# A change to a kernel

A Trainium2 kernel in raw Bass. Each change is traced through the code before it is run; then its result is given, and at the end why.

## The inputs

From the reference program:

~~~python
kernel_name = 'mk_conv_preact_d2_conv_nhwc64_85dc10'
_drawn_inputs = setup_inputs
def setup_inputs(seed: int = 0):
    np.random.seed(seed)
    _w = jnp.asarray
    def _rec_inputs():
        import jax
        import jax.numpy as jnp
        _gk = jax.random.key(seed)
        x = -0.000125 + 0.9999 * jax.random.normal(jax.random.fold_in(_gk, 1), (8, 256, 256, 64), jnp.float32)
        return x
    x = _rec_inputs()
    def _L0_conv_setup():
        import jax, jax.numpy as jnp
        import numpy as np
        MODES = 16
        DIMS = 2
        WIDTH = 64
        key = jax.random.key(seed)
        k1, k2, k3, k4 = jax.random.split(key, 4)
        scale = 1.0 / (np.sqrt(2.0) * WIDTH * WIDTH)
        bound = np.sqrt(1.0 / WIDTH)
        x = jax.random.normal(k1, (8, 256, 256, WIDTH), dtype=jnp.float32)
        conv = scale * jax.random.normal(k2, (2, MODES, MODES, WIDTH, WIDTH), dtype=jnp.float32)
        skip_kernel = jax.random.uniform(k3, (WIDTH, WIDTH), minval=-bound, maxval=bound, dtype=jnp.float32)
        skip_bias = jax.random.uniform(k4, (WIDTH,), minval=-bound, maxval=bound, dtype=jnp.float32)
        return {'x': x, 'conv': conv, 'skip_kernel': skip_kernel, 'skip_bias': skip_bias}
    _L0_conv_all = _L0_conv_setup()
    _L0_conv_in = {k: v for k, v in _L0_conv_all.items() if k in ('conv', 'skip_kernel', 'skip_bias', )}
    del _L0_conv_all
    def _L1_conv_setup():
        import jax, jax.numpy as jnp
        import numpy as np
        def _complex_matmul_2d(a, w):
            wr, wi = (w[..., 0], w[..., 1])
            ar, ai = (jnp.real(a), jnp.imag(a))
            out_r = jnp.einsum('bixy,ioxy->boxy', ar, wr) - jnp.einsum('bixy,ioxy->boxy', ai, wi)
            out_i = jnp.einsum('bixy,ioxy->boxy', ai, wr) + jnp.einsum('bixy,ioxy->boxy', ar, wi)
            return out_r + 1j * out_i
        key = jax.random.key(seed)
        ks = jax.random.split(key, 5)
        B, M, N, C, NM = (16, 256, 256, 64, 32)
        x = jax.random.normal(ks[0], (B, M, N, C), dtype=jnp.float32)
        fw_scale = 1.0 / (C * C) ** 0.5 * 0.5
        fw1 = jax.random.normal(ks[1], (C, C, NM, NM, 2), dtype=jnp.float32) * fw_scale
        fw2 = jax.random.normal(ks[2], (C, C, NM, NM, 2), dtype=jnp.float32) * fw_scale
        W = jax.random.normal(ks[3], (C, C), dtype=jnp.float32) * (1.0 / C ** 0.5)
        b = jnp.zeros((C,), dtype=jnp.float32)
        return {'x': x, 'fw1': fw1, 'fw2': fw2, 'W': W, 'b': b}
    _L1_conv_all = _L1_conv_setup()
    _L1_conv_in = {k: v for k, v in _L1_conv_all.items() if k in ('fw1', 'fw2', 'W', 'b', )}
    del _L1_conv_all
    return {
        "x": x,
        "L0_conv_conv": _L0_conv_in["conv"],
        "L0_conv_skip_kernel": _L0_conv_in["skip_kernel"],
        "L0_conv_skip_bias": _L0_conv_in["skip_bias"],
        "L1_conv_fw1": _L1_conv_in["fw1"],
        "L1_conv_fw2": _L1_conv_in["fw2"],
        "L1_conv_W": _L1_conv_in["W"],
        "L1_conv_b": _L1_conv_in["b"],
    }
def setup_inputs(seed=0):
    import zlib
    import numpy as np
    out = dict(_drawn_inputs(seed))
    spreads = {'L1_conv_b': (0.0, 0.1)}
    factors = {'L0_conv_conv': 200.0, 'L1_conv_fw1': 200.0, 'L1_conv_fw2': 200.0, 'L1_conv_W': 200.0}
    for name, (base, spread) in spreads.items():
        noise = np.random.default_rng([zlib.crc32(name.encode()), seed]).standard_normal(out[name].shape)
        drawn = base * np.exp(spread * noise) if base else spread * noise
        out[name] = jnp.asarray(drawn.astype(out[name].dtype))
    for name, factor in factors.items():
        out[name] = (out[name] * factor).astype(out[name].dtype)
    return out
~~~

## The kernel

This version passes the check below. Parts that the changes do not touch are left out, as marked.

~~~python
from contextlib import ExitStack
import numpy as np
import concourse.bass as bass
from concourse import mybir
F32 = mybir.dt.float32
F16 = mybir.dt.float16
ALU = mybir.AluOpType
ACT = mybir.ActivationFunctionType
AX = mybir.AxisListType
N = 256
C = 64
P = 128
HALVES = N // P
K0 = 16
K1 = 32
EPS = 1e-5
CW = 16
# ... lines 18 to 24 stand in the diff
    def sb(self, name, shape, dt=F32):
        return self.stack.enter_context(self.nc.sbuf_tensor(name, shape, dt))
    def ps(self, name, shape, dt=F32):
        return self.stack.enter_context(self.nc.psum_tensor(name, shape, dt))
    def sem(self, name):
        return self.stack.enter_context(self.nc.semaphore(name))
    def __enter__(self):
        return self
    def __exit__(self, *e):
        return self.stack.__exit__(*e)
def load_constants(nc, pairs):
    with Memory(nc) as m:
        landed = m.sem("constants_landed")
        with nc.Block() as block:
            @block.sync
            def _(sp):
                for dst, src in pairs:
                    sp.dma_start(dst, src).then_inc(landed, 16)
                sp.wait_ge(landed, 16 * len(pairs))
def pass_1(nc, B, x, modes_x, gram, rows_dft, cols_dft, eye):
    with Memory(nc) as m:
        stage = [[m.sb(f"stage{s}_{i}", [P, CW, C]) for i in range(QUADS)] for s in range(2)]
        parts = [m.sb(f"parts{s}", [P, QUADS, CW, 2 * C], F16) for s in range(2)]
        rows = [m.sb(f"rows{i}", [P, C, P]) for i in range(2)]
        turned = m.sb("rows_turned", [P, P, C])
        modes = m.sb("modes", [P, K1 // 2, 2 * K1])
        row_ps = [m.ps(f"row_ps{i}", [P, ROW_W, C]) for i in range(2)]
        gram_ps = m.ps("gram_ps", [P, 512])
        turn_ps = [m.ps(f"turn_ps{i}", [P, TURN_C, P]) for i in range(2)]
        mode_ps = [m.ps(f"mode_ps{i}", [P, K1 // 4, 2 * K1]) for i in range(2)]
        landed = [[m.sem(f"stage_landed{s}_{i}") for i in range(QUADS)] for s in range(2)]
# ... lines 56 to 72 left out
        def images(eng, image):
            image(0, 0, False, False)
            with eng.Fori(0, (B - 2) // 2) as n:
# ... lines 76 to 79 left out
        def _(sp):
            with sp.Fori(0, B) as b:
                for t in range(STEPS):
                    for i in range(QUADS):
                        hh, blk = divmod(i, 2)
                        sp.wait_ge(low, (b * STEPS + t) * QUADS + i + 1)
                        sp.dma_start(
                            stage[t % 2][i][:, :, :],
                            x[bass.ds(b, 1), hh * P:(hh + 1) * P, blk * P + t * CW:blk * P + (t + 1) * CW, :]
                            .rearrange("o h w c -> h (o w) c")).then_inc(landed[t % 2][i], 16)
# ... lines 90 to 92 left out
        def _(act):
            def split(b, t, i):
                act.wait_ge(landed[t % 2][i], 16 * (b * (STEPS // 2) + t // 2 + 1))
                if i == 0:
                    act.wait_ge(parts_used, b * STEPS + t + 1)
                nc.scalar.activation(parts[t % 2][:, i, :, 0:C], stage[t % 2][i][:, :, :], ACT.Copy).then_inc(high, 1)
            def take_rows(b, parity, t, lag):
# ... lines 100 to 103 left out
                nc.scalar.activation(rows[parity][:, :, j:j + ROW_W], row_ps[0][:, :, :].rearrange("p w c -> p c w"),
                                     ACT.Copy).then_inc(rows_taken[0], 1)
            def take_turn(b, s):
# ... lines 107 to 110 left out
                nc.scalar.activation(turned[:, :, c:c + TURN_C], turn_ps[0][:, :, :].rearrange("p c n -> p n c"),
                                     ACT.Copy).then_inc(turn_taken[0], 1)
            def take_modes(b):
                act.wait_ge(modes_ready, 2 * b + 2)
                act.wait_ge(modes_stored, 32 * b + 1)
                nc.scalar.activation(modes[:, 0:K1 // 4, :], mode_ps[0][:, :, :], ACT.Copy,
                                     scale=1 / 256).then_inc(modes_taken, 1)
            def store_modes(b, last):
                act.wait_ge(modes_taken, 2 * b + 4)
                for q in range(2):
                    dst = modes_x[b:b + 1] if last else modes_x[bass.ds(b, 1), :, :, :, :]
# ... lines 122 to 143 left out
            act.sem_inc(modes_stored, 1)
# ... lines 145 to 153 left out
        def _(dve):
            dve.sem_inc(low, 2 * QUADS)
            dve.sem_inc(gram_taken, 1)
            dve.sem_inc(modes_taken, 2)
            for i in range(2):
                dve.sem_inc(rows_taken[i], 1)
                dve.sem_inc(turn_taken[i], 1)
            dve.sem_inc(parts_used, 2)
            dve.sem_inc(modes_ready, 1)
# ... lines 163 to 167 left out
            def take_rows(b, parity, t, lag):
# ... lines 169 to 172 left out
                nc.vector.tensor_copy(rows[parity][:, :, j:j + ROW_W],
# ... lines 174 to 181 left out
            def take_gram(b):
                dve.wait_ge(parts_used, (b + 1) * STEPS + 2)
                nc.vector.tensor_copy(gram[:, bass.ds(b, 1), :].rearrange("p o c -> p (o c)"),
# ... lines 185 to 218 left out
        def _(pe):
# ... lines 220 to 247 left out
            def turn(b, parity, s):
# ... lines 249 to 251 left out
                for i in range(2):
                    pe.wait_ge(turn_taken[i], b * TURN_STEPS + s + 1)
                    for c in range(TURN_C):
                        last = nc.tensor.transpose(turn_ps[i][:, c, :],
                                                   rows[parity][:, (2 * s + i) * TURN_C + c, :], eye[:, :])
                    last.then_inc(turn_ready, 1)
            def columns(b, s):
# ... lines 259 to 261 left out
                for kp in range(s * KP_STEP, (s + 1) * KP_STEP):
                    i, j = divmod(kp, KP // 2)
# ... lines 264 to 266 left out
                    for blk in range(2):
                        for ri in range(2):
                            at = blk * C + ri * K1 + 2 * kp
                            last = nc.tensor.matmul(mode_ps[i][:, j, :],
                                                    turned[:, at:at + 2, :].rearrange("p k c -> p (k c)"),
# ... lines 272 to 274 left out
                        last.then_inc(modes_ready, 1)
            def image(b, parity, lag, last):
                for t in range(STEPS):
                    for half in range(2):
                        row_products(b, t, half)
                        gram_products(b, t, half)
                        s = 2 * t + half
                        if lag and s < TURN_STEPS:
                            turn(b - 1, 1 - parity, s)
                        elif lag:
                            columns(b - 1, s - TURN_STEPS)
            pe.sem_inc(turn_ready, 2 * TURN_STEPS)
            images(pe, image)
            for s in range(TURN_STEPS):
                turn(B - 1, 1, s)
            for s in range(HALF_STEPS - TURN_STEPS):
# ... lines 291 to 298 stand in the diff
    MB = 32
    XB = 8
    xm = x1_modes
    with Memory(nc) as m:
        products = m.sb("products", [P, B, C])
        scratch = m.sb("scratch", [P, B, C])
        sums = m.sb("sums", [P, 2, B])
        means = m.sb("means", [P, 2, B])
        var = m.sb("var", [P, B])
        std = m.sb("std", [P, B])
        rstd = m.sb("rstd", [P, B])
        shift = m.sb("shift", [P, B])
        A = m.sb("A", [P, B, C])
        const = m.sb("const", [C, B])
        mixed_in = m.sb("mixed_in", [P, MODES, 2, B])
        weights = [fw_first[:, :, :, :].rearrange("p o x y -> p (o x y)")[:, i * MC * C:(i + 1) * MC * C]
                   .rearrange("p (m o) -> p m o", o=C) for i in range(2)]
        S = m.sb("S", [C, 2, K0, B, K0])
# ... lines 317 to 322 left out
        zeros = m.sb("zeros", [B * (K1 - K0), (ROWS - COS_0) * C], F16)
        ps_products = m.ps("ps_products", [P, 512])
        ps_small = m.ps("ps_small", [P, 512])
        ps_mix = [m.ps(f"ps_mix{i}", [P, 512]) for i in range(2)]
        ps_apply = [m.ps(f"ps_apply{i}", [P, 512]) for i in range(2)]
        ps_plane = [m.ps(f"ps_plane{i}", [P, XB, C]) for i in range(2)]
        modes_landed = m.sem("modes_landed")
        fw_landed = m.sem("fw_first_landed")
# ... lines 331 to 355 left out
        zeroed = m.sem("plane_zeroed")
        zeros_stored = m.sem("zeros_stored")
# ... lines 358 to 362 left out
        BANKS = MODES // MB
        PIECES = 4 * B
        def piece(t):
            b, q = divmod(t, 4)
            return xm[0:C, b, :, :, :].rearrange("c x r y -> c (x r y)")[:, q * 512:(q + 1) * 512]
        def pieces_of(bank):
            return range(bank * PIECES // BANKS, (bank + 1) * PIECES // BANKS)
        def plane_slots(t):
            plane, q = divmod(t, K0 // XB)
            return [plane_parts[:, plane, part, q * XB:(q + 1) * XB, :] for part in range(2)]
        @block.sync
        def _(sp):
            for b in range(B):
                sp.dma_start(xm[0:C, b, :, :, :], modes_x[b]).then_inc(modes_landed, 16)
                sp.dma_start(xm[C:, b, 0:K0, :, :], modes_x[b, :, 0:K0]).then_inc(modes_landed, 16)
            for k in range(MODES // MC):
                if k >= 2:
                    sp.wait_ge(mix_ready, (k - 1) * MC // MB)
                for r in range(2):
                    sp.dma_start(
                        weights[k % 2][r * C:(r + 1) * C, :, :],
                        w["conv"][r].rearrange("x y i o -> i (x y) o")[:, k * MC:(k + 1) * MC, :],
# ... lines 385 to 391 stand in the diff
                    for part in range(2):
                        sp.dma_start(planes_d[:, part, g, 0:K0, row:row + K0 - first, :].rearrange("b y k c -> b y (k c)"),
                                     plane_parts[:, plane, part, first:, :].rearrange("p k c -> p (k c)"),
                                     ).then_inc(planes_stored, 16)
            for b in range(B):
                sp.wait_ge(x1_ready[b % 2], b // 2 + 1)
                sp.dma_start(xm[C:2 * C, b, :, :, :], xm[0:C, b, :, :, :]).then_inc(x1_copied, 16)
            sp.wait_ge(x1_copied, 16 * B)
            sp.wait_ge(planes_stored, 16 * 8)
            sp.wait_ge(fw_landed, 32)
        @block.gpsimd
        def _(pool):
            nc.gpsimd.memset(zeros[:, :], 0.0).then_inc(zeroed, 1)
            pool.wait_ge(zeroed, 1)
            for d, other in ((slice(0, C), 1), (slice(C, P), 0)):
                nc.gpsimd.memset(apply[d, :, :, :, other], 0.0).then_inc(zeroed, 1)
            pool.wait_ge(zeroed, 3)
            for part in range(2):
                for g in range(2):
                    pool.dma_start(planes_d[:, part, g, K0:K1, COS_0:ROWS, :].rearrange("b y k c -> b y (k c)"),
                                   zeros[:, :]).then_inc(zeros_stored, 16)
# ... lines 413 to 416 left out
            pool.wait_ge(zeros_stored, 16 * 4)
        @block.scalar
        def _(act):
            for n in range(2):
                act.wait_ge(var_ready, n + 1)
                nc.scalar.activation(std[0:P >> n, :], var[0:P >> n, :], ACT.Sqrt).then_inc(std_ready, 1)
                if n == 1:
                    act.wait_ge(centered, 1)
                    for b in range(1, B, 2):
                        v = xm[0:C, b, :, :, :].rearrange("p x r y -> p (x r y)")
                        nc.scalar.activation(v, v, ACT.Copy, scale=rstd[0:C, b:b + 1]).then_inc(x1_ready[1], 1)
                    break
                def high(t):
                    nc.scalar.activation(xm_parts[t % 2][:, 0, :], piece(t), ACT.Copy, scale=1 / 16).then_inc(xm_high, 1)
# ... lines 431 to 433 left out
                for t in range(PIECES):
                    act.wait_ge(U_ready, t + 1)
                    nc.scalar.activation(piece(t), ps_apply[t % 2][0:C, :], ACT.Copy).then_inc(U_taken, 1)
                    if t + 2 < PIECES:
                        high(t + 2)
                for t in range(6):
# ... lines 440 to 442 left out
                    for dst in (plane_slots(t)[0], planes[t % 2][:, :, :]):
                        nc.scalar.activation(dst, ps_plane[t % 2][0:B * K0, :, :], ACT.Copy).then_inc(plane_taken, 1)
        @block.vector
        def _(dve):
            count = [0]
            def step(ins):
# ... lines 449 to 451 left out
            def norm(n, rows):
                dve.wait_ge(means_ready, n + 1)
                step(nc.vector.tensor_copy(means[0:rows, :, :].rearrange("p s b -> p (s b)"), ps_small[0:rows, 0:2 * B]))
                step(nc.vector.tensor_tensor(var[0:rows, :], means[0:rows, 0, :], means[0:rows, 0, :], ALU.mult))
                step(nc.vector.tensor_tensor(var[0:rows, :], means[0:rows, 1, :], var[0:rows, :], ALU.subtract))
                nc.vector.tensor_scalar(var[0:rows, :], var[0:rows, :], 0.0, EPS, ALU.max, ALU.add).then_inc(var_ready, 1)
                dve.wait_ge(std_ready, n + 1)
                step(nc.vector.reciprocal(rstd[0:rows, :], std[0:rows, :]))
                step(nc.vector.tensor_tensor(std[0:rows, :], rstd[0:rows, :], rstd[0:rows, :], ALU.mult))
                step(nc.vector.tensor_tensor(std[0:rows, :], std[0:rows, :], var[0:rows, :], ALU.mult))
                step(nc.vector.tensor_scalar(std[0:rows, :], std[0:rows, :], -0.5, 1.5, ALU.mult, ALU.add))
                step(nc.vector.tensor_tensor(rstd[0:rows, :], rstd[0:rows, :], std[0:rows, :], ALU.mult))
                nc.vector.scalar_tensor_tensor(out=shift[0:rows, :], in0=means[0:rows, 0, :], scalar=-1.0,
                                               in1=rstd[0:rows, :], op0=ALU.mult, op1=ALU.mult).then_inc(shift_ready, 1)
                dve.wait_ge(shift_ready, n + 1)
            dve.wait_ge(products_ready, 1)
            step(nc.vector.tensor_copy(products[:, :, :].rearrange("p b c -> p (b c)"), ps_products[:, 0:B * C]))
            for b in range(B):
                ins = nc.vector.tensor_tensor(scratch[:, b, :], products[:, b, :], w["eye_twice"][:, :], ALU.mult)
            step(ins)
            step(nc.vector.tensor_reduce(sums[:, 1, :], scratch[:, :, :], AX.X, ALU.add))
            step(nc.vector.tensor_scalar(sums[:, 1, :], sums[:, 1, :], 1 / N / N, None, ALU.mult))
# ... lines 474 to 476 left out
            for b in range(B):
                ins = nc.vector.scalar_tensor_tensor(out=A[:, b, :], in0=w["skip"][:, :], scalar=rstd[:, b:b + 1],
                                                     in1=w["eye_twice"][:, :], op0=ALU.mult, op1=ALU.add)
            ins.then_inc(A_ready, 1)
            for b in range(B):
                for d in range(2):
                    rows = slice(d * C, (d + 1) * C)
                    for r in range(2):
                        src = xm[rows, b, 0:K0, r if d == 0 else 1 - r, 0:K0]
                        dst = mixed_in[rows, :, r, b].rearrange("p (x y) -> p x y", x=K0)
                        nc.vector.tensor_scalar(dst, src, rstd[rows, b:b + 1], -1.0 if (d, r) == (1, 0) else 1.0,
                                                ALU.mult, ALU.mult)
            dve.wait_ge(const_ready, 1)
            step(nc.vector.tensor_scalar(const[:, :], ps_small[0:C, 64:64 + B], w["skip_bias"][:, 0:1], float(N),
                                         ALU.add, ALU.mult))
            for d in range(2):
                rows = slice(d * C, (d + 1) * C)
                ins = nc.vector.scalar_tensor_tensor(out=mixed_in[rows, 0, d, :], in0=shift[rows, :], scalar=float(N),
                                                     in1=mixed_in[rows, 0, d, :], op0=ALU.mult, op1=ALU.add)
                step(ins)
            dve.sem_inc(input_ready, 1)
            halves = [slice(0, C), slice(C, P)]
            for j, d in enumerate(halves):
                ins = nc.vector.tensor_scalar(apply[d, :, 0, :, j], A[d, :, :], 16.0, None, ALU.mult)
            step(ins)
# ... lines 502 to 508 left out
            for t in range(BANKS):
# ... lines 510 to 522 left out
            dve.wait_ge(mix_taken, BANKS)
            step(nc.vector.tensor_tensor(S[:, 0, 0, :, 0], S[:, 0, 0, :, 0], const[:, :], ALU.add))
            dve.sem_inc(S_ready, 1)
            def flat(t):
                return t[:, :, :, :, :].rearrange("p r x b y -> p (r x b y)")
            step(nc.vector.tensor_copy(S_weighted[:, :, :, :, 0], S[:, :, :, :, 0]))
            step(nc.vector.tensor_scalar(flat(S_real), flat(S_weighted), 0.5, None, ALU.mult))
            nc.vector.tensor_copy(S_real[:, 0, 0, :, 0], S[:, 0, 0, :, 0])
            step(nc.vector.memset(S_real[:, 1, 0, :, 0], 0.0))
            dve.wait_ge(U_taken, 4 * B)
            for b in range(B):
                for r in range(2):
                    ins = nc.vector.tensor_tensor(xm[0:C, b, 0:K0, r, 0:K0], xm[0:C, b, 0:K0, r, 0:K0],
                                                  S_real[:, r, :, b, :], ALU.add)
            step(ins)
            for b in range(B):
                for r in range(2):
                    ins = nc.vector.scalar_tensor_tensor(out=S_real[:, r, :, b, :], in0=xm[0:C, b, 0:K0, r, 0:K0],
                                                         scalar=2.0, in1=S_real[:, r, :, b, :], op0=ALU.mult,
                                                         op1=ALU.subtract)
            step(ins)
            step(nc.vector.tensor_tensor(flat(S_real), flat(S_real), flat(S_weighted), ALU.mult))
            step(nc.vector.tensor_reduce(cross_sum[:, :], S_real[:, :, :, :, :].rearrange("p r x b y -> p b (r x) y"),
                                         AX.XY, ALU.add))
            dve.wait_ge(square_ready, 1)
            step(nc.vector.tensor_tensor(cross_sum[:, :], cross_sum[:, :], ps_small[0:C, 128:128 + B], ALU.add))
# ... lines 549 to 558 left out
        def _(pe):
# ... lines 560 to 586 left out
            for t in range(BANKS):
# ... lines 588 to 592 left out
                for j in range(MB):
                    mode = t * MB + j
                    last = nc.tensor.matmul(ps_mix[t % 2][0:C, j * 2 * B:(j + 1) * 2 * B],
                                            weights[k % 2][:, mode % MC, :],
# ... lines 597 to 608 left out
            last.then_inc(square_ready, 1)
            pe.wait_ge(S_ready, 1)
            for t in range(6):
                plane, q = divmod(t, K0 // XB)
                if t >= 2:
                    pe.wait_ge(plane_taken, 2 * (t - 1))
                r, eye = ((0, "eye"), (1, "eye"), (0, "minus_eye"))[plane]
                for x in range(XB):
                    last = nc.tensor.matmul(ps_plane[t % 2][0:B * K0, x, :],
                                            S[:, r, q * XB + x, :, :].rearrange("c b y -> c (b y)"), w[eye][0:C, 0:C],
                                            start=True, stop=True)
                last.then_inc(plane_ready, 1)
            pe.wait_ge(sums_ready, 3)
            nc.tensor.matmul(ps_small[0:C, 0:2 * B], w["pair_mean"][0:C, 0:C], sums[0:C, :, :].rearrange("p s b -> p (s b)"),
                             start=True, stop=True).then_inc(means_ready, 1)
def mixing_1(nc, B, x1_modes, fw, fw_first, mixed):
# ... lines 625 to 742 stand in the diff
    STEP = 3
    STEPS = 2 * Q // STEP
    LOADS = 4
    STORES = 11
    with Memory(nc) as m:
        raw = [m.sb(f"raw{i}", [P, 2, 2, Q, C, 2]) for i in range(2)]
        T = [m.sb(f"T{f}", [P, Q, 2, C]) for f in range(2)]
        GH = [m.sb(f"GH{i}", [P, Q, 2, 2, C]) for i in range(2)]
        turned = [m.sb(f"turned{i}", [P, STEP, P]) for i in range(2)]
        out = [m.sb(f"project_out{i}", [P, 2, 2, 2, Q, C], F16) for i in range(2)]
        ps_turn = [m.ps(f"ps_turn{i}", [P, STEP, P]) for i in range(2)]
        ps_out = [m.ps(f"ps_out{i}", [P, STEP, 2, C]) for i in range(4)]
        cleared = m.sem("raw_cleared")
        landed = [m.sem(f"raw_landed{i}") for i in range(2)]
        combined = m.sem("combined")
        summed = m.sem("summed")
# ... lines 759 to 763 left out
        stored = [m.sem(f"planes_stored{i}") for i in range(2)]
        block = m.stack.enter_context(nc.Block())
        def out_slots(b, s):
            h, q = divmod(s * STEP, Q)
            return [out[b % 2][:, h, part, :, q:q + STEP, :] for part in range(2)]
        @block.sync
        def _(sp):
            def load(b):
                v = raw[b % 2]
                for f in range(2):
                    src = mixed[f, b].rearrange("r x y q w -> (x y) r (q w)")
                    sp.dma_start(v[:, f, :, 0:Q - 1, :, :].rearrange("p r k o w -> p r (k o w)"),
                                 src[0:P]).then_inc(landed[b % 2], 16)
                    sp.dma_start(v[0:K1, f, :, Q - 1, :, :].rearrange("p r o w -> p r (o w)"),
                                 src[P:, :, 0:2 * C]).then_inc(landed[b % 2], 16)
            for b in range(min(B, 2)):
                sp.wait_ge(cleared, b + 1)
                load(b)
            for b in range(B):
                if b + 2 < B:
                    sp.wait_ge(combined, 4 * (b + 1))
                    load(b + 2)
# ... lines 786 to 798 left out
                for rows, src in stores:
                    sp.dma_start(rows, src).then_inc(stored[b % 2], 16)
            for i in range(min(B, 2)):
                sp.wait_ge(stored[i], 16 * STORES * ((B - i + 1) // 2))
        @block.vector
        def _(dve):
            def combine(b):
                dve.wait_ge(landed[b % 2], 16 * LOADS * (b // 2 + 1))
# ... lines 807 to 843 left out
        def _(pe):
            def turn(n):
                b, s = divmod(n, STEPS)
# ... lines 847 to 850 left out
                for j in range(STEP):
                    h, q = divmod(s * STEP + j, Q)
# ... lines 853 to 872 left out
        def _(act):
            def take_turn(n):
# ... lines 875 to 877 left out
                nc.scalar.activation(turned[n % 2][:, :, :], ps_turn[n % 2][:, :, :], ACT.Copy).then_inc(turn_taken, 1)
            take_turn(0)
            for n in range(B * STEPS):
                b, s = divmod(n, STEPS)
                if n + 1 < B * STEPS:
                    take_turn(n + 1)
                if b >= 2 and s == 0:
                    act.wait_ge(stored[b % 2], 16 * STORES * (b // 2))
                act.wait_ge(out_ready, n + 1)
                nc.scalar.activation(out_slots(b, s)[0], ps_out[n % 4][:, :, :, :].rearrange("p j g c -> p g j c"),
                                     ACT.Copy, scale=PROJECT_SCALE).then_inc(out_high, 1)
# ... lines 889 to 891 left out
ROWS = ROWS_1 + 2 * K0 - 1
# ... lines 893 to 900 left out
UW = 8
# ... lines 902 to 907 left out
GC = 4
GROUPS_2 = C // GC
LAST_TABLES = ("eye", "waves_w", "waves_h1", "waves_h0")
TURN_GROUPS = 2
PARTS_2 = GROUPS_2 // TURN_GROUPS
TILE_SHAPE = [P, WB // UW, C, UW]
def pass_2(nc, B, x, y, apply, planes, w):
    with Memory(nc) as m:
# ... lines 916 to 924 left out
        ps_col = [m.ps(f"ps_col{i}", [P, WB // UW, GC, UW]) for i in range(2)]
        ps_turn = [m.ps(f"ps_xt{i}", [P, UW // 2, P]) for i in range(2)]
        ps_y = [m.ps(f"ps_y{i}", [P, C, UW]) for i in range(2)]
        ps_wave = [m.ps(f"ps_wave{i}", [P, C, UW]) for i in range(2)]
# ... lines 929 to 946 left out
        def group_of(u):
            t, g = divmod(u, UB)
# ... lines 949 to 952 left out
        def _(sp):
            def load(b, ch):
                wq, hh = chunk_at(ch)
                sp.wait_ge(turn_ready, (b * CHUNKS + ch + 1) * UNITS)
                sp.dma_start(x_in[ch % X_SLOTS][:, :, :],
                             x[bass.ds(b, 1), hh * P:(hh + 1) * P, wq * W2:(wq + 1) * W2, :]
                             .rearrange("o h w c -> h (o w) c")).then_inc(x_landed[ch % X_SLOTS], 16)
            def load_planes(b):
                v = planes[bass.ds(b, 1)].rearrange("o q g y k c -> (o q g y) k c")
# ... lines 962 to 973 left out
            def image(b, last):
                for ch in range(CHUNKS):
                    wq, hh = chunk_at(ch)
                    sp.wait_ge(y_done, b * U + (ch + 1) * UNITS + 2)
                    sp.dma_start(y[bass.ds(b, 1), hh * P:(hh + 1) * P, wq * W2:(wq + 1) * W2, :]
                                 .rearrange("o h w c -> h (o w) c"),
                                 y_out[ch % Y_SLOTS][:, :, :]).then_inc(y_stored[ch % Y_SLOTS], 16)
                    if ch + X_SLOTS < CHUNKS:
                        load(b, ch + X_SLOTS)
                    elif not last:
                        load(b + 1, ch + X_SLOTS - CHUNKS)
# ... lines 985 to 990 left out
            for i in range(Y_SLOTS):
                sp.sem_inc(y_stored[i], 1)
            sp.sem_inc(planes_turned, 1)
            load_planes(0)
            for n in range(X_SLOTS):
                load(0, n)
            fill_tiles(0, 0)
            with sp.Fori(0, B - 1) as b:
# ... lines 999 to 1007 left out
        def _(pool):
            pool.wait_ge(planes_turned, 1)
            for b in range(B):
# ... lines 1011 to 1013 left out
                for n in range(PARTS_2):
                    part = slice(n * TURN_GROUPS * GC, (n + 1) * TURN_GROUPS * GC)
                    nc.gpsimd.tensor_copy(by_channel[:, part, AGAIN:],
                                          D[:, COS_1 + 1:SIN_1, part].rearrange("p k c -> p c k"))
                    nc.gpsimd.tensor_copy(by_channel[:, part, 0:ROWS],
                                          D[:, :, part].rearrange("p k c -> p c k")).then_inc(planes_turned, 1)
        @block.scalar
        def _(act):
            def columns(b, t, g):
                act.wait_ge(col_ready, group_number(b, t, g) + 1)
                nc.scalar.activation(columns_of(high_tile[t], g), column_bank(g), ACT.Copy, scale=1 / 16).then_inc(col_high, 1)
            def split(b, u):
                act.wait_ge(turn_ready, b * U + u + 1 + X_SLOTS * UNITS)
                act.wait_ge(y_ready, b * U + u + 1)
                nc.scalar.activation(turned[u % 2][:, 0, :, :], ps_turn[u % 2][:, :, :], ACT.Copy).then_inc(turn_high, 1)
# ... lines 1029 to 1044 left out
            act.sem_inc(relu_ready, 2)
# ... lines 1046 to 1048 left out
            with act.Fori(0, B - 1) as b:
# ... lines 1050 to 1052 left out
        def _(dve):
            dve.sem_inc(col_taken, 2)
            dve.sem_inc(turn_split, 2)
            dve.sem_inc(y_done, 2)
# ... lines 1057 to 1066 left out
            def image(b, last):
                for u in range(U):
# ... lines 1069 to 1072 left out
                    ch, j = divmod(u, UNITS)
# ... lines 1074 to 1090 left out
            with dve.Fori(0, B - 1) as b:
# ... lines 1092 to 1094 left out
        def _(pe):
            pe.sem_inc(turn_ready, X_SLOTS * UNITS)
            pe.sem_inc(y_ready, 2)
            def turn(b, u):
                ch, j = divmod(u, UNITS)
# ... lines 1100 to 1102 left out
                for k in range(UW // 2):
                    at = j * UW + 2 * k
                    last = nc.tensor.transpose(ps_turn[u % 2][:, k, :], x_in[ch % X_SLOTS][:, at:at + 2, :]
# ... lines 1106 to 1116 left out
            def image(b, last):
                for u in range(U):
                    ch, j = divmod(u, UNITS)
# ... lines 1120 to 1130 left out
                    for q, v in enumerate((high, low)):
                        mm = nc.tensor.matmul(ps_wave[u % 2][:, :, :], w["waves_h1"][:, hh, q, :], v,
                                              start=(q == 0), stop=(q == 1))
                    mm.then_inc(wave_ready, 1)
# ... lines 1135 to 1143 left out
                    for k in range(UW // 2):
                        for n, (p, q) in enumerate(((0, 0), (0, 1), (1, 0))):
                            mm = nc.tensor.matmul(
                                ps_y[u % 2][:, :, 2 * k:2 * k + 2], turned[u % 2][:, p, k, :],
                                apply[:, bass.ds(b, 1), q, :, :].rearrange("p o c w -> p (o c) w"),
                                start=False, stop=(n == 2 and k == UW // 2 - 1))
                    mm.then_inc(y_ready, 1)
# ... lines 1151 to 1153 left out
            with pe.Fori(0, B - 1) as b:
                image(b, False)
            image(B - 1, True)
def dft_constants():
# ... lines 1158 to 1176 left out
    rows = parts(np.concatenate([np.cos(a), -np.sin(a[1:])], 0))
    high, low = rows[:, :, 0], rows[:, :, 1]
    e = np.zeros((P, HALVES, 2, P), np.float16)
# ... lines 1180 to 1194 left out
def prepare(nc, w):
    with Memory(nc) as m:
# ... lines 1197 to 1199 left out
        def _(dve):
            project, re, im = w["project"], slice(0, C), slice(C, 2 * C)
# ... lines 1202 to 1204 left out
            for h, rows, cols in ((0, re, re), (0, im, im), (1, im, re)):
                nc.vector.tensor_tensor(project[rows, h, cols], w["W"][rows, :], w["eye"][rows, rows],
# ... lines 1207 to 1209 left out
def two_fourier_layers(nc, x, conv, skip_kernel, skip_bias, fw1, fw2, W, bias, y, tables):
    B = x.shape[0]
    scratch = {}
    for name, shape, dt in (("modes_x", (B, C, K1, 2, K1), F32), ("planes", (B, 2, 2, K1, ROWS, C), F16),
                            ("mixed", (2, B, 2, K1 // 8 + 1, K1, 8, 2 * C), F32)):
        scratch[name] = nc.dram_tensor(name, shape, dt, kind="Internal").ap()
    with Memory(nc) as m:
# ... lines 1217 to 1219 left out
        first = early.enter_context(Memory(nc))
        for name, t in tables.items():
            if name not in LAST_TABLES:
                w[name] = first.sb(f"c_{name}", list(t.shape), t.dtype)
        loads = [(w[name][:], tables[name]) for name in tables]
        for name, shape in (("skip", [P, C]), ("W", [P, C]), ("project", [P, 2, 2 * C]), ("skip_bias", [C, 1]),
                            ("bias", [1, C]), ("bias_n", [1, C])):
            w[name] = first.sb(f"w_{name}", shape)
        for d in range(2):
            loads.append((w["skip"][d * C:(d + 1) * C, :], skip_kernel))
            loads.append((w["W"][d * C:(d + 1) * C, :], W))
        loads.append((w["skip_bias"][:, :], skip_bias.unsqueeze(1)))
        loads.append((w["bias"][:, :], bias.unsqueeze(0)))
        w["conv"] = conv
        load_constants(nc, loads)
        prepare(nc, w)
        gram = first.sb("gram", [P, B, 2 * C])
# ... lines 1237 to 1243 stand in the diff
        early.close()
        pass_2(nc, B, x, y, apply, scratch["planes"], w)
def kernel(x, L0_conv_conv, L0_conv_skip_kernel, L0_conv_skip_bias, L1_conv_fw1, L1_conv_fw2, L1_conv_W, L1_conv_b):
    import concourse.bacc as bacc
    from concourse.bass_utils import run_bass_kernel_spmd
    nc = bacc.Bacc("TRN2", target_bir_lowering=False, num_devices=1)
    given = {"x": x, "conv": L0_conv_conv, "skip_kernel": L0_conv_skip_kernel, "skip_bias": L0_conv_skip_bias,
             "fw1": L1_conv_fw1, "fw2": L1_conv_fw2, "W": L1_conv_W, "b": L1_conv_b}
    arrays = {}
    def take(name, a, kind="ExternalInput"):
        a = np.ascontiguousarray(a)
        arrays[name] = a
        return nc.dram_tensor(name, a.shape, mybir.dt.from_np(a.dtype), kind=kind).ap()
    args = [take(f"in_{name}", a) for name, a in given.items()]
    tables = {name: take(f"table_{name}", a) for name, a in dft_constants().items()}
    y = nc.dram_tensor("out_y", np.shape(x), F32, kind="ExternalOutput").ap()
    two_fourier_layers(nc, *args, y, tables)
    return run_bass_kernel_spmd(nc, [arrays], core_ids=[0]).results[0]["out_y"]
~~~

## The check

Each version is built for the chip and then run in the instruction-level simulator with its race detector on. The run must end, and the outputs must be finite and agree with the reference within bounds. A version can fail by a data race, a semaphore race, a deadlock, NaN or inf, wrong values, a read of memory that it has not written, or a refusal by the build. The simulator fills memory that was never written with NaN and refuses most reads of bytes that still belong to an earlier tile.

## Change 1, to the kernel above

~~~diff
--- before.py
+++ after.py
@@ -18,7 +18,8 @@
 QUADS = 4
 ROW_W = 8
 TURN_C = 4
-KC = 2
+KC = 4
+OH = C // 2
 class Memory:
     def __init__(self, nc):
         self.nc, self.stack = nc, ExitStack()
@@ -291,8 +292,8 @@
                 columns(B - 1, s)
 def fw_slot(weights, f):
     return weights[f * C:(f + 1) * C, :, :, :].rearrange("i o x y -> i o (x y)")
-def fw_chunk(fw, at):
-    return fw.rearrange("i o x y r -> i o (x y r)")[:, :, bass.ds(at, KC * 2 * K1)]
+def fw_chunk(fw, at, part):
+    return fw.rearrange("i o x y r -> i o (x y r)")[:, part * OH:(part + 1) * OH, at:at + KC * 2 * K1]
 def norm_0(nc, B, gram, apply, modes_x, planes_d, x1_modes, fw, fw_first, w):
     MODES = K0 * K0
     MC = 64
@@ -385,7 +386,7 @@
                     ).then_inc(weights_landed[k % 2], 16)
             sp.wait_ge(mix_ready, BANKS)
             for f in range(2):
-                sp.dma_start(fw_slot(fw_first, f), fw_chunk(fw[f], 0)).then_inc(fw_landed, 16)
+                sp.dma_start(fw_slot(fw_first, f), fw_chunk(fw[f], 0, 0)).then_inc(fw_landed, 16)
             for g in range(2):
                 for first, row, plane in ((0, COS_0, g), (1, SIN_0, g + 1)):
                     sp.wait_ge(plane_split, 2 * (plane + 1))
@@ -625,118 +626,144 @@
     SL = 2
     MG = K1 // 4
     R = 2 * 2 * B
+    PASSES = C // OH
+    CHUNK_STEPS = PASSES * KC
+    BANKS = 4
+    TURN = 8
     with Memory(nc) as m:
-        weights = [fw_first] + [m.sb(f"fw{i}", [P, C, KC, 2 * K1]) for i in range(1, SL)]
-        blocks = [m.sb(f"blocks{i}", [P, 2, B, 2, K1]) for i in range(2)]
-        out = [m.sb(f"mix_out{i}", [P, MG, 2 * C]) for i in range(2)]
-        zeros = m.sb("mix_zeros", [2 * B, K1 * 2 * C])
-        ps = [[m.ps(f"mix_ps{i}{h}", [P, MG // 2, 2 * C]) for h in range(2)] for i in range(2)]
+        weights = [fw_first] + [m.sb(f"fw{i}", [P, OH, KC, 2 * K1]) for i in range(1, SL)]
+        blocks = [m.sb(f"blocks{i}", [P, 2, B, 2, K1]) for i in range(KC)]
+        out = [m.sb(f"mix_out{i}", [P, MG, KC, 2 * C]) for i in range(2)]
+        zeros = m.sb("mix_zeros", [2 * B, K1 // 2 * 2 * C])
+        ps = [m.ps(f"mix_ps{i}", [P, MG, 2 * OH]) for i in range(BANKS)]
         landed = [m.sem(f"fw_landed{i}") for i in range(SL)]
         zeroed = m.sem("zeroed")
         zeros_stored = m.sem("mix_zeros_stored")
         placed = m.sem("placed")
         ready = m.sem("mix1_ready")
-        taken_low = m.sem("mix1_taken_low")
-        taken_high = m.sem("mix1_taken_high")
-        stored = [m.sem(f"mix1_stored{i}") for i in range(2)]
+        taken_even = m.sem("mix1_taken_even")
+        taken_odd = m.sem("mix1_taken_odd")
+        stored_0 = [m.sem(f"mix1_stored_0{i}") for i in range(2)]
+        stored_1 = [m.sem(f"mix1_stored_1{i}") for i in range(2)]
         block = m.stack.enter_context(nc.Block())
-        TURN = 8
-        AHEAD = SL * KC
-        assert TURN // KC % SL == 0
+        CHUNKS_1 = K1 // KC
+        LOADS = CHUNKS_1 * PASSES
         @block.sync
         def _(sp):
-            def load(t, i):
-                at = sp.snap((t * (TURN // KC) + i) * (KC * 2 * K1))
-                sp.wait_ge(ready, t * TURN + (i + 1) * KC)
+            def load(n):
+                chunk, part = divmod(n, PASSES)
+                if n >= SL:
+                    sp.wait_ge(ready, (n - SL + 1) * KC)
                 for f in range(2):
-                    sp.dma_start(fw_slot(weights[i % SL], f), fw_chunk(fw[f], at)).then_inc(landed[i % SL], 16)
+                    sp.dma_start(fw_slot(weights[n % SL], f), fw_chunk(fw[f], chunk * KC * 2 * K1, part)
+                                 ).then_inc(landed[n % SL], 16)
+            def store(chunk):
+                sp.wait_ge(taken_even, ((chunk + 1) * CHUNK_STEPS + BANKS) // 2)
+                sp.wait_ge(taken_odd, ((chunk + 1) * CHUNK_STEPS + BANKS) // 2)
+                k, q = divmod(chunk * KC, TURN)
+                for j in range(4):
+                    sp.dma_start(mixed[0, :, :, k, j * MG:(j + 1) * MG, q:q + KC, :].rearrange("b r y q w -> (b r) y (q w)"),
+                                 out[chunk % 2][32 * j:32 * j + R // 2, :, :, :].rearrange("p y q w -> p y (q w)"),
+                                 ).then_inc(stored_0[chunk % 2], 16)
             sp.sem_inc(landed[0], 32)
-            with sp.Fori(0, K1 // TURN - 1) as t:
-                for i in range(TURN // KC):
-                    load(t, i + 1)
-            for i in range(TURN // KC - 1):
-                at = (K1 - TURN + (i + 1) * KC) * 2 * K1
-                sp.wait_ge(ready, K1 - TURN + (i + 2) * KC)
-                for f in range(2):
-                    slot = (i + 1) % SL
-                    sp.dma_start(fw_slot(weights[slot], f), fw_chunk(fw[f], at)).then_inc(landed[slot], 16)
+            for n in range(1, SL):
+                load(n)
+            for chunk in range(CHUNKS_1):
+                for n in range(chunk * PASSES + SL, (chunk + 1) * PASSES + SL):
+                    if n < LOADS:
+                        load(n)
+                store(chunk)
+            for i in range(2):
+                sp.wait_ge(stored_0[i], 64 * (CHUNKS_1 // 2) + 1)
         @block.gpsimd
         def _(pool):
-            for i in range(2):
+            for i in range(KC):
                 nc.gpsimd.memset(blocks[i][:, :, :, :, :], 0.0).then_inc(zeroed, 1)
             nc.gpsimd.memset(zeros[:, :], 0.0).then_inc(zeroed, 1)
-            pool.wait_ge(zeroed, 3)
+            pool.wait_ge(zeroed, KC + 1)
             for f, x in ((0, K1 // TURN), (1, 0)):
-                pool.dma_start(mixed[f, :, :, x, :, 0, :].rearrange("b r y w -> (b r) y w"),
-                               zeros[:, :].rearrange("p (y w) -> p y w", w=2 * C)).then_inc(zeros_stored, 16)
-            with pool.Fori(0, K1 // TURN) as t:
-                for i in range(TURN):
-                    pool.wait_ge(ready, t * TURN + i + 1 + AHEAD - 2)
-                    for f in range(2):
-                        rows = slice(f * C, (f + 1) * C)
-                        nc.gpsimd.tensor_copy(blocks[i % 2][rows, f, :, :, :].rearrange("p b r y -> p b (r y)"),
-                                              x1_modes[rows, :, bass.ds(t * TURN + i, 1), :, :]
-                                              .rearrange("p b o r y -> p b (o r y)")).then_inc(placed, 1)
-            pool.wait_ge(zeros_stored, 32)
+                for y in (0, K1 // 2):
+                    pool.dma_start(mixed[f, :, :, x, y:y + K1 // 2, 0, :].rearrange("b r y w -> (b r) y w"),
+                                   zeros[:, :].rearrange("p (y w) -> p y w", w=2 * C)).then_inc(zeros_stored, 16)
+            for x in range(K1):
+                if x >= KC:
+                    pool.wait_ge(ready, x // KC * CHUNK_STEPS - KC + x % KC + 1)
+                for f in range(2):
+                    rows = slice(f * C, (f + 1) * C)
+                    nc.gpsimd.tensor_copy(blocks[x % KC][rows, f, :, :, :].rearrange("p b r y -> p b (r y)"),
+                                          x1_modes[rows, :, x, :, :].rearrange("p b r y -> p b (r y)")).then_inc(placed, 1)
+            pool.wait_ge(zeros_stored, 64)
         @block.tensor
         def _(pe):
-            pe.sem_inc(ready, AHEAD)
             with pe.Fori(0, K1 // TURN) as t:
-                for i in range(TURN):
-                    if i % KC == 0:
-                        chunk = i // KC
-                        pe.wait_ge(landed[chunk % SL], 32 * (t * (TURN // AHEAD) + chunk // SL + 1))
-                    pe.wait_ge(placed, 2 * (t * TURN + i + 1))
-                    pe.wait_ge(taken_low, t * TURN + i + 1)
-                    pe.wait_ge(taken_high, t * TURN + i + 1)
-                    for h in range(2):
-                        for g in range(h * MG // 2, (h + 1) * MG // 2):
-                            for j in range(4):
-                                y = MG * j + g
-                                last = nc.tensor.matmul(
-                                    ps[i % 2][h][32 * j:32 * j + R, g % (MG // 2), :],
-                                    blocks[i % 2][:, :, :, :, y].rearrange("p f b r -> p (f b r)"),
-                                    weights[i // KC % SL][:, :, i % KC, 2 * y:2 * y + 2],
-                                    start=True, stop=True, tile_position=(0, 32 * j))
-                    last.then_inc(ready, 1)
+                for i in range(TURN // KC):
+                    for part in range(PASSES):
+                        n = i * PASSES + part
+                        pe.wait_ge(landed[n % SL], 32 * (t * (TURN // KC * PASSES // SL) + n // SL + 1))
+                        for k in range(KC):
+                            step = n * KC + k
+                            if part == 0:
+                                pe.wait_ge(placed, 2 * (t * TURN + i * KC + k + 1))
+                            pe.wait_ge((taken_even, taken_odd)[k % 2], t * (TURN * PASSES // 2) + step // 2 + 1)
+                            for g in range(MG):
+                                for j in range(4):
+                                    y = MG * j + g
+                                    last = nc.tensor.matmul(
+                                        ps[step % BANKS][32 * j:32 * j + R, g, :],
+                                        blocks[k][:, :, :, :, y].rearrange("p f b r -> p (f b r)"),
+                                        weights[n % SL][:, :, k, 2 * y:2 * y + 2],
+                                        start=True, stop=True, tile_position=(0, 32 * j))
+                            last.then_inc(ready, 1)
         def quadrants():
             return [slice(32 * j, 32 * j + R) for j in range(4)] if R < 32 else [slice(0, P)]
         @block.scalar
         def _(act):
-            act.sem_inc(taken_low, 2)
+            act.sem_inc(taken_even, BANKS // 2)
             for i in range(2):
-                act.sem_inc(stored[i], 1)
+                act.sem_inc(stored_0[i], 1)
             with act.Fori(0, K1 // TURN) as t:
-                for i in range(TURN):
-                    x = t * TURN + i
-                    act.wait_ge(ready, x + 1 + AHEAD)
-                    act.wait_ge(stored[i % 2], t * (128 * TURN // 2) + 128 * (i // 2) + 1)
-                    for rows in quadrants():
-                        last = nc.scalar.activation(out[i % 2][rows, 0:MG // 2, :], ps[i % 2][0][rows, :, :], ACT.Copy)
-                    last.then_inc(taken_low, 1)
-                    act.wait_ge(taken_low, x + 3)
-                    act.wait_ge(taken_high, x + 3)
-                    for f in range(2):
-                        k, q = (t, i) if f == 0 else (K1 // TURN - (i > 0) - t, -i % TURN)
-                        for j in range(4):
-                            act.dma_start(
-                                mixed[f].rearrange("b r x y q w -> (b r) x y q w")
-                                [:, bass.ds(k, 1), j * MG:(j + 1) * MG, q, :].rearrange("p o y w -> p (o y) w"),
-                                out[i % 2][32 * j + f * R // 2:32 * j + (f + 1) * R // 2, :, :],
-                                ).then_inc(stored[i % 2], 16)
+                for i in range(TURN // KC):
+                    act.wait_ge(stored_0[i], 64 * t + 1)
+                    act.wait_ge(stored_1[i], 64 * KC * t + 1)
+                    for part in range(PASSES):
+                        for k in range(KC):
+                            step = (i * PASSES + part) * KC + k
+                            if k % 2 == 0:
+                                act.wait_ge(ready, t * (TURN * PASSES) + step + 1)
+                                for rows in quadrants():
+                                    last = nc.scalar.activation(out[i][rows, :, k, part * 2 * OH:(part + 1) * 2 * OH],
+                                                                ps[step % BANKS][rows, :, :], ACT.Copy)
+                                last.then_inc(taken_even, 1)
+                            if part < PASSES - 1:
+                                continue
+                            act.wait_ge((taken_even, taken_odd)[k % 2],
+                                        t * (TURN * PASSES // 2) + step // 2 + 1 + BANKS // 2)
+                            x = i * KC + k
+                            at, q = K1 // TURN - (x > 0) - t, -x % TURN
+                            for j in range(4):
+                                act.dma_start(
+                                    mixed[1].rearrange("b r x y q w -> (b r) x y q w")
+                                    [:, bass.ds(at, 1), j * MG:(j + 1) * MG, q, :].rearrange("p o y w -> p (o y) w"),
+                                    out[i][32 * j + R // 2:32 * j + R, :, k, :]).then_inc(stored_1[i], 16)
             for i in range(2):
-                act.wait_ge(stored[i], 128 * (K1 // 2) + 1)
+                act.wait_ge(stored_1[i], 64 * KC * (K1 // TURN) + 1)
         @block.vector
         def _(dve):
-            dve.sem_inc(taken_high, 2)
+            dve.sem_inc(taken_odd, BANKS // 2)
+            for i in range(2):
+                dve.sem_inc(stored_1[i], 1)
             with dve.Fori(0, K1 // TURN) as t:
-                for i in range(TURN):
-                    x = t * TURN + i
-                    dve.wait_ge(ready, x + 1 + AHEAD)
-                    dve.wait_ge(stored[i % 2], t * (128 * TURN // 2) + 128 * (i // 2) + 1)
-                    for rows in quadrants():
-                        last = nc.vector.tensor_copy(out[i % 2][rows, MG // 2:, :], ps[i % 2][1][rows, :, :])
-                    last.then_inc(taken_high, 1)
+                for i in range(TURN // KC):
+                    dve.wait_ge(stored_0[i], 64 * t + 1)
+                    dve.wait_ge(stored_1[i], 64 * KC * t + 1)
+                    for part in range(PASSES):
+                        for k in range(1, KC, 2):
+                            step = (i * PASSES + part) * KC + k
+                            dve.wait_ge(ready, t * (TURN * PASSES) + step + 1)
+                            for rows in quadrants():
+                                last = nc.vector.tensor_copy(out[i][rows, :, k, part * 2 * OH:(part + 1) * 2 * OH],
+                                                             ps[step % BANKS][rows, :, :])
+                            last.then_inc(taken_odd, 1)
 PROJECT_SCALE = 1.0 / (N * float(np.sqrt(np.float32(N * (N // 2 + 1)))))
 def project_1(nc, B, mixed, planes_d, w):
     Q = K1 // 4 + 1
@@ -1237,7 +1264,7 @@
         pass_1(nc, B, x, scratch["modes_x"], gram, w["rows_dft"], w["cols_dft"], w["eye"])
         with Memory(nc) as mm:
             x1_modes = mm.sb("x1_modes", [P, B, K1, 2, K1])
-            fw_first = mm.sb("fw_first", [P, C, KC, 2 * K1])
+            fw_first = mm.sb("fw_first", [P, OH, KC, 2 * K1])
             norm_0(nc, B, gram, apply, scratch["modes_x"], scratch["planes"], x1_modes, (fw1, fw2), fw_first, w)
             mixing_1(nc, B, x1_modes, (fw1, fw2), fw_first, scratch["mixed"])
         project_1(nc, B, scratch["mixed"], scratch["planes"], w)
~~~

### Trace

1. The hunks in order.
- Constants: `KC` goes from 2 to 4, and `OH = 32` is new.
- `fw_chunk`: a static slice `at:at+256` and an output-channel half `part`.
- `norm_0`: the first load becomes `fw_chunk(fw[f], 0, 0)`. Its `weights` view of `fw_first` is unchanged.
- `mixing_1` buffers: `weights` is [P,32,4,64], there are four `blocks`, `out` is [P,8,4,128], `zeros` is halved, and there are four `ps` of [P,8,64]. New semaphores are `taken_even`, `taken_odd`, `stored_0` and `stored_1`.
- Sync: unrolled `load(n)` and a new `store(chunk)` into `mixed[0]`.
- GpSimd: five memsets, four zero DMAs, an unrolled copy loop.
- Tensor, Scalar, Vector: 16 steps per trip. Scalar takes even `k` and stores to `mixed[1]`, Vector takes odd `k`.
- Caller: `fw_first` is [P,32,4,64].

2. Numbers and space. B=8, R=32, MG=8, PASSES=2, CHUNK_STEPS=8, CHUNKS_1=8, LOADS=16, 4 trips, 64 steps.
- `fw_first` holds 32·4·64 = 8192 floats, as before, so the `norm_0` view of 2·64·64 still fits.
- Each `ps` is 8·64·4 = 2048 bytes, one bank. A matmul writes 64 columns from a [32,2] moving pattern.
- SBUF per partition: x1_modes 64 KiB, two weights 64, blocks 16, out 32, zeros 8, total 184 against 164 before. `gram` adds 4 KiB. The table sizes are in lines left out, so the total cannot be formed.

3. Weight slots. Load n waits `ready >= (n-1)*4`; the preset `pe.sem_inc(ready, AHEAD)` is gone, so `ready` counts finished steps.
- Load 2 waits for 4: steps 0-3 used slot 0.
- Load 15 waits for 56: load 13 was used by steps 52-55.
- The PE waits `landed[n%2] >= 32*(2t + n//2 + 1)`. Global load 0 is met by `sem_inc(landed[0], 32)`, its data waited in `norm_0` by `fw_landed >= 32`. Load 2 needs 64. Load 15 (t=3, n=3) needs 256, which is eight loads on slot 1.
- Can a later load fill an earlier count? Load n+2 issues only after the steps of load n, which follow that wait, so no.

4. `blocks`. The copy for x≥4 waits `x//4*8 - 4 + x%4 + 1`. For x=4 that is 5: step 4 (chunk 0, part 1, k=0) is the last reader of `blocks[0]`. For x=31 it is 56: step 55 is chunk 6, part 1, k=3. The PE waits `placed >= 2*(x+1)` at part 0, and part 1 follows it in matmul order. The memsets are covered by `zeroed >= 5`.

5. PSUM reuse. The bank is `step % 4 = k`, so Scalar alone reads banks 0 and 2 and Vector alone reads 1 and 3.
- Both `taken` semaphores start at 2. Global step s waits `s//2 + 1`.
- s=0 needs 1 and s=2 needs 2, both preset.
- s=4 needs `taken_even` 3, the copy of step 0. s=5 needs `taken_odd` 3, the copy of step 1.
- s=63 needs 32, which is 30 odd copies, up to step 59, the previous user of bank 3.
- The readers wait `ready >= 16t + step + 1`, incremented on the last matmul. The Trainium skill, "TensorE: Matmul & The Clock Gate", states that matmuls end in program order, so that increment covers all 32.

6. Stores out of `out`.
- `store(c)` waits both counts at `4c + 6`, which is 2 plus four copies per chunk, so chunk c is complete on both engines.
- Scalar's DMA of `out[i][..., k, :]` at part 1 waits `8t + step//2 + 3`. For t=0, i=0, k=0, step 4, it needs 5: copies of steps 0, 2, 4. For k=1, step 5, it needs `taken_odd` 5: steps 1, 3, 5. Both column halves are written by then.

7. Overwriting `out[i]`. `stored_0[i]` gains 64 per chunk and `stored_1[i]` gains 4·4·16 = 256. The waits are `64t + 1` and `256t + 1`, over a preset of 1.
- Could partial DMA counts meet them? The next stores on slot i depend on copies made after these waits, so only the full count does.
- Does Vector's wait `stored_0[i] >= 1` at t=0 have one source? Only Scalar's preset can come first, since `store(0)` needs Vector's copies. Likewise `stored_1` needs copies that follow Scalar's own wait.
- The final waits are 64·4+1 = 257 and 256·4+1 = 1025, matching the totals.

8. Deadlock. Sync order is load 1, 2, 3, store 0, load 4, 5, store 1.
- Load 3 waits `ready` 8 (chunk 0 done, needing loads 0 and 1).
- Load 5 waits 16 (chunk 1, needing loads 2 and 3, already issued).
- Copies of chunk 2 need store 0, issued before load 4.
- Scalar at k=1 waits on Vector's copy of step 5, which needs PE step 5, which needs earlier copies, load 1 and the placed `blocks`.
- No cycle forms.

9. Layout. The column in `out` is `part*64 + 2*o_local + w = 2*o + w`, the old (o, w) order.
- Rows `32j + (f b r)`: f=0 takes 16 rows at `32j` and f=1 takes 16 at `32j+16`, as before.
- `store`: chunk 0 gives (k,q)=(0,0), chunk 1 gives (0,4), chunk 7 gives (3,4). Each is x = 8k+q, with `(q w)` contiguous on both sides.
- `mixed[1]`: `at, q` repeats the old formula with x in 0..7. t=0, x=0 gives (4,0); t=3, x=7 gives (0,1).
- `fw_chunk` offset is `chunk*256`, and `weights[:, :, k, 2y:2y+2]` picks mode x = 4·chunk + k.

10. Zero fill and descriptors. `zeros` has 2048 floats, viewed as 16×128. Two halves cover y 0..31 for `mixed[0]` at (4,0) and `mixed[1]` at (0,0), and neither is a store target. `zeros_stored >= 64` matches four DMAs. A weight DMA has 64·32 runs of 1 KiB, far below the per-engine descriptor limit.

11. Operands. Scalar and Vector read fp32 PSUM and write a strided 128-partition SBUF view. GpSimd's memsets and copies touch SBUF only, and its copies write disjoint rows. Every byte of `out[i]` is written each chunk (all k, both parts) before a DMA reads it.

12. Weighing. No fault follows from the printed lines. The riskiest new access is Scalar's DMA of columns that Vector wrote, closed by `act.wait_ge((taken_even, taken_odd)[k % 2], ... + 1 + BANKS // 2)`, with the later overwrite closed by the `stored_1` wait. The open point is SBUF growth of 20 KiB on a total that cannot be formed; the halved `zeros` gives back 8 KiB within that figure. The forecast is a pass, with a refusal for space as the remaining risk.

Verdict before the run: it passes the check (chance of passing: 80 in 100).

### Result

The version passed the check. It also gave the right result on a Trainium2 chip.

## Why change 1 passed

A near version failed with a data race:

~~~text
PsumBankConflict: PSUM bank conflict (core 0): Activation READ(mix_ps0) and the earlier DVE READ(mix_ps0) both use PSUM bank 0, partitions 0-31, and nothing orders them: the earlier instruction is DVE instruction #630 and engine Activation is only synchronized with DVE instructions through #629.
Prior Instruction I-7682 : DVE TensorCopy wait:S[mix1_ready]>=R[DVE_tmp_7679] out=[dt.float32@mix_out0_set+2048:[[4096, 128], [512, 4], [1, 64]]] in=[dt.float32@mix_ps0_set+256:[[512, 128], [1, 256]]]  update:S[mix1_taken_high]++1
[cut]
~~~

From that version to this one (the hunks that bear on the fault; 5 others are left out):

~~~diff
--- before.py
+++ after.py
@@ -730,13 +729,14 @@
                         for k in range(KC):
                             step = (i * PASSES + part) * KC + k
-                            act.wait_ge(ready, t * (TURN * PASSES) + step + 1)
-                            for rows in quadrants():
-                                last = nc.scalar.activation(out[i][rows, 0:MG // 2, k, part * 2 * OH:(part + 1) * 2 * OH],
-                                                            ps[step % BANKS][rows, 0:MG // 2, :], ACT.Copy)
-                            last.then_inc(taken_low, 1)
+                            if k % 2 == 0:
+                                act.wait_ge(ready, t * (TURN * PASSES) + step + 1)
+                                for rows in quadrants():
+                                    last = nc.scalar.activation(out[i][rows, :, k, part * 2 * OH:(part + 1) * 2 * OH],
+                                                                ps[step % BANKS][rows, :, :], ACT.Copy)
+                                last.then_inc(taken_even, 1)
                             if part < PASSES - 1:
                                 continue
-                            act.wait_ge(taken_low, t * (TURN * PASSES) + step + 1 + BANKS)
-                            act.wait_ge(taken_high, t * (TURN * PASSES) + step + 1 + BANKS)
+                            act.wait_ge((taken_even, taken_odd)[k % 2],
+                                        t * (TURN * PASSES // 2) + step // 2 + 1 + BANKS // 2)
                             x = i * KC + k
                             at, q = K1 // TURN - (x > 0) - t, -x % TURN
@@ -758,11 +758,11 @@
                     dve.wait_ge(stored_1[i], 64 * KC * t + 1)
                     for part in range(PASSES):
-                        for k in range(KC):
+                        for k in range(1, KC, 2):
                             step = (i * PASSES + part) * KC + k
                             dve.wait_ge(ready, t * (TURN * PASSES) + step + 1)
                             for rows in quadrants():
-                                last = nc.vector.tensor_copy(out[i][rows, MG // 2:, k, part * 2 * OH:(part + 1) * 2 * OH],
-                                                             ps[step % BANKS][rows, MG // 2:, :])
-                            last.then_inc(taken_high, 1)
+                                last = nc.vector.tensor_copy(out[i][rows, :, k, part * 2 * OH:(part + 1) * 2 * OH],
+                                                             ps[step % BANKS][rows, :, :])
+                            last.then_inc(taken_odd, 1)
 PROJECT_SCALE = 1.0 / (N * float(np.sqrt(np.float32(N * (N // 2 + 1)))))
 def project_1(nc, B, mixed, planes_d, w):
~~~

The weak place is the emptying of `ps`. Each `mix_ps{i}` is now [P, 8, 64] in fp32, 2048 bytes, a single bank. The kernel before the change let Scalar and Vector copy the same step at once, and was safe because `ps[i % 2][0]` and `ps[i % 2][1]` were separate 2 KiB tensors.

The near version kept that split inside one bank: Scalar read `ps[step % BANKS][rows, 0:MG // 2, :]` and Vector read `[rows, MG // 2:, :]`. Both were released by the same `ready` count, with no wait between them. The message shows this pair: the DVE copy reads `mix_ps0_set+256`, 256 floats (4·64), and Activation reads the same bank 0.

The rule comes from the Trainium skill, "PSUM — Partial Sum Buffer": two engines on one bank and quadrant at once collide, even read against read on disjoint columns, and readers get wrong data. The message agrees with it. The near version on a chip: not run.

This version divides by step. `if k % 2 == 0` gives Scalar the even `k`, and `for k in range(1, KC, 2)` gives Vector the odd `k`, each copying `ps[step % BANKS][rows, :, :]` whole. With `KC = BANKS = 4`, `step % BANKS` equals `k`, so each bank has one reading engine.

The trace in hindsight. Step 5 decided it: bank equals `k`, one reader per bank. Step 12 ranked Scalar's DMA of Vector's columns as riskiest; the near version failed at bank sharing instead.

Step 2 is false in "184 against 164 before". The old total is 64 + 64 + 8 (two `blocks` of 4 KiB) + 8 (two `out` of 4 KiB) + 16 (`zeros`) = 160 KiB. Step 12's "growth of 20 KiB" is therefore 24 KiB.

The space doubt of steps 2 and 12 rested on left-out table sizes; the successful build settles it. The semaphore counts in steps 3 to 8 recount correctly.

To carry over. When a change reshapes or merges PSUM tensors that Scalar and Vector both empty, compute each tensor's bytes per partition and list which engines read each bank. Disjoint columns of one bank and quadrant do not separate two readers; different banks or a wait between them do.
